# A change to a kernel

A Trainium2 kernel in raw Bass. Each change is traced through the code before it is run; then its result is given, and at the end why.

## The inputs

From the reference program:

~~~python
kernel_name = 'mk_decoder_postln_d1_seqx_r8_4ce92a'
~~~

The reference program's inputs, by name, type and shape:

~~~text
x: float32 [16, 64, 256]
ctx_512: float32 [16, 64, 64]
L0_attn_slope_rate: float32 [16, 1, 1]
L0_attn_w_qkv: float32 [256, 6144]
L0_attn_w_gate: float32 [256, 2048]
L0_attn_w_out: float32 [2048, 256]
L0_attn_rms_weight: float32 [2048]
L0_xattn_Wc: float32 [256, 256]
L0_xattn_bc: float32 [256]
L0_ffn_Wg: float32 [8, 256]
L0_ffn_w1: float32 [8, 704, 256]
L0_ffn_w3: float32 [8, 704, 256]
L0_ffn_w2: float32 [8, 256, 704]
~~~

## The kernel

This version passes the check below. Parts that the changes do not touch are left out, as marked.

~~~python
from contextlib import ExitStack
import concourse.bass as bass
import concourse.mybir as mybir
from concourse.alu_op_type import AluOpType as ALU
ACT = mybir.ActivationFunctionType
F32 = mybir.dt.float32
F32R = mybir.dt.float32r
I32 = mybir.dt.int32
U32 = mybir.dt.uint32
AX_X = mybir.AxisListType.X
P = 128
BATCHES, SEQ, HID = 16, 64, 256
T = BATCHES * SEQ
KT = HID // P
TT = T // P
H, D = 16, 128
HALF = 512
TH = HALF // P
PAIRS = H // 2
STEPS = 2 * H
GROUPS, HD = 4, 16
XH = GROUPS * 4
CTX = GROUPS * HD
ROWS = 32
NR = P // ROWS
E, INTER = 8, 704
ITILES = -(-INTER // P)
HB = INTER // 2
ITAIL = INTER - (ITILES - 1) * P
SLOTS = 4
MIN_TILES = 2 * T // P
MAX_TILES = MIN_TILES + E - 1
TABLE = MAX_TILES + 2
EPS_RMS = 1e-6
EPS_LN = 1e-5
def decoder_layer(nc, d):
    with ExitStack() as ctx:
        def sb(name, shape, dt=F32):
            return ctx.enter_context(nc.sbuf_tensor(name, shape, dt))
        def psum(name):
            return ctx.enter_context(nc.psum_tensor(name, [P, 512], F32))
        def sem(name):
            return ctx.enter_context(nc.semaphore(name))
        acc = sb("acc", [P, TT, HID])
        rms_w = sb("rms_w", [P, H])
        slope = sb("slope", [P, H])
        ident = sb("ident", [P, P])
        ones = sb("ones", [P, P])
        before = sb("before", [P, P])
# ... lines 50 to 77 left out
        base = sb("base", [P, E])
# ... lines 79 to 111 left out
        which = sb("which", [P, TABLE], I32)
# ... lines 113 to 117 left out
        x_sorted = nc.dram_tensor("x_sorted", (E * T, HID), F32, kind="Internal").ap()
        y_sorted = nc.dram_tensor("y_sorted", (E * T, HID), F32, kind="Internal").ap()
        rms_r = sb("rms_r", [P, TT])
        region = ExitStack()
        def early(name, shape, dt=F32):
            return region.enter_context(nc.sbuf_tensor(name, shape, dt))
        ctx_rows = early("ctx_rows", [P, BATCHES, CTX])
        x_raw = early("x_raw", [P, KT, T])
        xh = early("xh", [P, KT, T], F32R)
        xl = early("xl", [P, KT, T], F32R)
        wa_raw = [early(f"w{a}_raw", [P, KT, 3, D]) for a in range(2)]
        wv_raw = early("wv_raw", [P, KT, 2, D])
        wo_raw = early("wo_raw", [P, 2, HID])
        wa_h = [early(f"w{a}_h", [P, KT, 3, D], F32R) for a in range(2)]
        wa_l = [early(f"w{a}_l", [P, KT, 3, D], F32R) for a in range(2)]
        wv_h = early("wv_h", [P, KT, 2 * D], F32R)
        wv_l = early("wv_l", [P, KT, 2 * D], F32R)
        wo_s = early("wo_s", [P, 2, HID])
        wo_h = early("wo_h", [P, 2, HID], F32R)
        wo_l = early("wo_l", [P, 2, HID], F32R)
        dist = early("dist", [P, P])
        visible = early("visible", [P, P])
        decay = early("decay", [P, H, P])
        qT = [early(f"qT{i}", [P, HALF]) for i in range(2)]
        kT = [early(f"kT{i}", [P, HALF]) for i in range(2)]
        tg = [early(f"tg{i}", [P, HALF]) for i in range(2)]
        pT = [early(f"pT{i}", [P, HALF]) for i in range(2)]
        v_sb = [early(f"v{c}", [P, TH, 2, D]) for c in range(2)]
        go = [early(f"go{i}", [P, HALF]) for i in range(2)]
        go_h = [early(f"go{a}_h", [P, T], F32R) for a in range(2)]
        go_l = [early(f"go{a}_l", [P, T], F32R) for a in range(2)]
        o_sq = [early(f"o_sq{i}", [P, HALF]) for i in range(2)]
        sq_acc = early("sq_acc", [P, T])
        region.close()
        xt_rows = [sb(f"xt_rows{i}", [P, HID]) for i in range(2)]
        xtT = [sb(f"xtT{i}", [P, KT, P]) for i in range(2)]
# ... lines 154 to 156 left out
        y_rows = [sb(f"y_rows{i}", [P, HID]) for i in range(2)]
        y_got = [x_rows, sb("y_got1", [P, TT, HID])]
        st3 = sb("st3", [P, TT, 6])
        mv3 = sb("mv3", [P, TT, 2])
        rs3 = sb("rs3", [P, TT])
        w13 = sb("w13", [P, SLOTS, KT, 2 * INTER])
        w2 = sb("w2", [P, E, ITILES, HID])
        sc_all = ctx.enter_context(nc.psum_tensor("ps_qkgv", [P, NR, 512], F32))
        ps_q, ps_k, ps_g, ps_v = (sc_all[:, r, :] for r in range(NR))
        ps_s, ps_o, ps_y0, ps_y1 = (psum(n) for n in ("ps_s", "ps_o", "ps_y0", "ps_y1"))
        ps_y = [ps_y0, ps_y1]
        s_x = [sem(f"x{c}_loaded") for c in range(2)]
        s_slope = sem("slope_loaded")
        s_small = sem("small_loaded")
        s_wa = [sem(f"w{a}_loaded") for a in range(2)]
        s_wv = sem("wv_loaded")
        s_wo = sem("wo_loaded")
        s_xs = [sem(f"x{c}_split") for c in range(2)]
        s_dist = sem("dist_made")
        s_vis = sem("visible_made")
        s_arg_pre = sem("slope_negated")
        s_arg = sem("decay_arg")
        s_exp = sem("decay_exp")
        s_decay = sem("decay_made")
# ... lines 181 to 187 left out
        s_s, s_p, s_o, s_go, s_sq = sem("scores_done"), sem("p_ready"), sem("o_done"), sem("go_ready"), sem("o_squared")
# ... lines 189 to 225 left out
        s_ht, s_hT = sem("hidden_turned"), [sem(f"hiddenT_ready{i}") for i in range(2)]
        s_yd, s_yr = sem("outputs_done"), sem("y_copied")
        s_yst = [sem(f"y_stored{i}") for i in range(2)]
        s_ga = [[sem(f"gathered{k}_{t}") for t in range(TT)] for k in range(2)]
        s_c1, s_c2, s_c3, s_c4 = sem("added_first"), sem("added_second"), sem("bn3"), sem("mv3")
        s_e3, s_r3, s_x3 = sem("eps3"), sem("rstd3"), sem("x3_ready")
        ps_sc = [sc_all[:, r, :] for r in range(NR)]
        ps_pt = [ps_s, ps_o]
        ps_x1, ps_x = ps_y0, ps_y1
        block = ctx.enter_context(nc.Block())
        CROSS_STEPS = range(-4, TT + 2)
        def has(p):
            return 0 <= p < TT
        def expert_steps(eng, stage):
            last = eng.value_load(steps[0:1, 0:1], min_val=MIN_TILES - 6, max_val=MAX_TILES - 5) + 3
            even = eng.value_load(steps[0:1, 1:2], min_val=0, max_val=1)
            stage(-1, 1, False, True, False)
            stage(0, 0, True, True, False)
            stage(1, 1, True, True, True)
            stage(2, 0, True, True, True)
            with eng.Fori(3, last, 2) as i:
                stage(i, 1, True, True, True)
                stage(i + 1, 0, True, True, True)
            stage(last, 1, True, True, True)
            with eng.If(even > 0):
                stage(last + 1, 0, True, True, True)
                stage(last + 2, 1, True, False, True)
                stage(last + 3, 0, False, False, True)
            with eng.Else():
                stage(last + 1, 0, True, False, True)
                stage(last + 2, 1, False, False, True)
        def later(i, n):
            return i >= n if isinstance(i, int) else n <= 3
        def one(t, i):
            return t[0:1, i:i + 1] if isinstance(i, int) else t[0:1, bass.ds(i, 1)]
        @block.sync
        def _(sp):
            def load_pair(i, first):
# ... lines 264 to 274 left out
                sp.dma_start(wa_raw[1][:, :, :, :], d["wa"][2 * i + 1]).then_inc(s_wa[1], 16)
            sp.dma_start(slope[:, :], d["slope"].to_broadcast([P, H])).then_inc(s_slope, 16)
            for c in range(2):
                sp.dma_start(x_raw[:, :, c * HALF:(c + 1) * HALF],
# ... lines 279 to 283 left out
            for hh in range(2):
                sp.dma_start(ctx_rows[hh * SEQ:(hh + 1) * SEQ, :, :],
                             d["ctx"].rearrange("(b t) d -> t b d", t=SEQ)).then_inc(s_cl, 16)
            with sp.Fori(1, PAIRS) as i:
                load_pair(i, False)
# ... lines 289 to 298 left out
            sp.dma_start(wg[:, :, :], d["wgT"].rearrange("(k p) n -> p k n", p=P)).then_inc(s_wl, 16)
            sp.dma_start(bc[:, :], d["bc"].to_broadcast([P, HID])).then_inc(s_wl, 16)
            sp.wait_ge(s_zt, 1)
            for rows in (x_sorted, y_sorted):
                sp.dma_start(rows.rearrange("(p t) n -> p t n", p=P),
                             zero[:, None, :].to_broadcast([P, E * TT, HID])).then_inc(s_xz, 16)
            def load_w13(e):
                sp.dma_start(w13[:, e % SLOTS, :, :], d["w13"][e]).then_inc(s_w13, 16)
                sp.wait_ge(s_w13, 16 * (e + 1))
            def load_w2(e):
                sp.dma_start(w2[:, e, 0:ITILES - 1, :], d["w2a"][e]).then_inc(s_w2, 16)
                sp.dma_start(w2[0:ITAIL, e, ITILES - 1, :], d["w2b"][e]).then_inc(s_w2, 16)
# ... lines 311 to 323 left out
            for t0, t1 in ((0, TT // 2), (TT // 2, TT - 2), (TT - 2, TT)):
                sp.wait_ge(s_x3, t1)
                sp.dma_start(d["out"].rearrange("(t p) n -> p t n", p=P)[:, t0:t1, :],
                             acc[:, t0:t1, :]).then_inc(s_out, 16)
            sp.wait_ge(s_out, 48)
        @block.scalar
        def _(act):
            act.wait_ge(s_arg, 1)
            nc.scalar.activation(decay[:, :, :], decay[:, :, :], ACT.Exp).then_inc(s_exp, 1)
            def values(n_v, c, part, wait_free, it):
                act.wait_ge(s_pv, n_v + 1)
                if wait_free:
                    act.wait_ge(s_o, 4 * it - 1 + c)
                nc.scalar.activation(v_sb[c][:, 2 * part:2 * part + 2, :, :],
                                     ps_v[:, :].rearrange("p (j a e) -> p j a e", j=2, a=2),
                                     ACT.Silu).then_inc(s_v, 1)
            def high(s):
                a, c = s // 2, s % 2
                nc.scalar.activation(go_h[a][:, c * HALF:(c + 1) * HALF], go[s % 2][:, :], ACT.Copy).then_inc(s_gh, 1)
            def step(it, s, first):
                n = 4 * it + s
                par = s % 2
                act.wait_ge(s_pq, n + 1)
                if not (first and s < 2):
                    act.wait_ge(s_s, n - 1)
                nc.scalar.activation(qT[par][:, :], ps_q[:, :], ACT.Silu).then_inc(s_q, 1)
                if s < 2:
                    values(4 * it + 2 * s, s, 0, not first, it)
                act.wait_ge(s_pk, n + 1)
                nc.scalar.activation(kT[par][:, :], ps_k[:, :], ACT.Silu).then_inc(s_k, 1)
                if s < 2:
                    values(4 * it + 2 * s + 1, s, 1, False, it)
                if not (first and s == 0):
                    act.wait_ge(s_go, n)
                    if not (first and s < 3):
                        act.wait_ge(s_sqa, n - 2)
                    nc.scalar.activation(o_sq[1 - par][:, :], ps_o[:, :], ACT.Square).then_inc(s_sq, 1)
                    high((s - 1) % 4)
                act.wait_ge(s_pg, n + 1)
                nc.scalar.activation(tg[par][:, :], ps_g[:, :], ACT.Tanh, scale=0.5).then_inc(s_g, 1)
            for s in range(4):
                step(0, s, True)
            act.wait_ge(s_vz, 1)
            act.wait_ge(s_cl, 32)
            for hh in range(2):
                rows = slice(hh * SEQ, (hh + 1) * SEQ)
                nc.scalar.activation(v_all[rows, :, :, hh * HD:(hh + 1) * HD],
                                     ctx_rows[rows, :, :].rearrange("p b (g d) -> p b g d", g=GROUPS),
                                     ACT.Copy).then_inc(s_va, 1)
            with act.Fori(1, PAIRS) as it:
                for s in range(4):
                    step(it, s, False)
            act.wait_ge(s_go, STEPS)
            act.wait_ge(s_sqa, STEPS - 2)
            nc.scalar.activation(o_sq[(STEPS - 1) % 2][:, :], ps_o[:, :], ACT.Square).then_inc(s_sq, 1)
            high(3)
            def exponentials(q, f):
                act.wait_ge(s_sub, 2 * q + f + 1)
                if f == 0 and q >= 2:
                    act.wait_ge(s_pr, q - 1)
                for h in range(f * XH // 2, (f + 1) * XH // 2):
                    ins = nc.scalar.activation(prob[q % 2][:, h, :], prob[q % 2][:, h, :], ACT.Exp,
                                               accum_out=prob_sum[q % 2][:, h:h + 1])
                if f == 1:
                    ins.then_inc(s_pe, 1)
            for p in CROSS_STEPS:
                if has(p + 3):
# ... lines 391 to 393 left out
                    nc.scalar.activation(x1T[(p + 3) % 2][:, :, :].rearrange("p k t -> p (k t)"),
                                         ps_o[:, 0:HID], ACT.Copy, scale=HD ** -0.5).then_inc(s_x1T, 1)
                if has(p - 1):
                    act.wait_ge(s_x2t, p)
                    if p >= 2:
                        act.wait_ge(s_rt, p - 1)
                    nc.scalar.activation(x2T[:, :, :].rearrange("p k t -> p (k t)"),
                                         ps_s[:, 0:HID], ACT.Copy).then_inc(s_x2T, 1)
                if has(p):
                    act.wait_ge(s_xot, p + 1)
# ... lines 404 to 418 left out
            act.wait_ge(s_row, 1)
            def load_tile(r, par):
                act.dma_start(xt_rows[par][:, :], x_sorted[bass.ds(r, P), :]).then_inc(s_xt[par], 16)
            def row_at(i):
                return act.value_load(one(row, i), min_val=0, max_val=E * T - P)
# ... lines 424 to 428 left out
            nc.scalar.activation(ratio[:, :], ratio[:, :], ACT.Exp).then_inc(s_rexp, 1)
            def expert_stage(i, par, h, t, y):
                nxt = 1 - par
                if h and t:
# ... lines 433 to 454 left out
                if h:
                    act.wait_ge(s_ht, i + 1)
                    if later(i, 2):
                        act.wait_ge(s_yd, i - 1)
                    nc.scalar.activation(hidT[par][:, 0:4, :].rearrange("p k t -> p (k t)"), ps_s[:, :], ACT.Copy
                                         ).then_inc(s_hT[0], 1)
            expert_steps(act, expert_stage)
        @block.gpsimd
        def _(pool):
            nc.gpsimd.iota(dist[:, :], pattern=[[1, P]], base=0, channel_multiplier=-1,
                           allow_small_or_imprecise_dtypes=True).then_inc(s_dist, 1)
            nc.gpsimd.memset(visible[:, :], 1.0).then_inc(s_vis, 1)
            pool.wait_ge(s_vis, 1)
            nc.gpsimd.affine_select(out=visible[:, :], in_=visible[:, :], compare_op=ALU.is_ge, fill=0.0,
                                    base=0, pattern=[[1, P]], channel_multiplier=-1).then_inc(s_vis, 1)
            pool.wait_ge(s_vis, 2)
            nc.gpsimd.memset(visible[0:SEQ, SEQ:P], 0.0).then_inc(s_vis, 1)
            pool.wait_ge(s_dist, 1)
            pool.wait_ge(s_vis, 3)
            nc.gpsimd.tensor_tensor(dist[:, :], dist[:, :], visible[:, :], ALU.mult).then_inc(s_dist, 1)
            nc.gpsimd.memset(sq_acc[:, :], 0.0).then_inc(s_zero, 1)
            nc.gpsimd.memset(acc[:, :, :], 0.0).then_inc(s_zero, 1)
            nc.gpsimd.memset(k_all[:, :, :, :], 0.0).then_inc(s_kz, 1)
            nc.gpsimd.memset(v_all[:, :, :, :], 0.0).then_inc(s_vz, 1)
            pool.wait_ge(s_exp, 1)
            nc.gpsimd.tensor_tensor(decay[:, :, :], decay[:, :, :],
                                    visible[:, None, :].to_broadcast([P, H, P]), ALU.mult).then_inc(s_decay, 1)
            nc.gpsimd.memset(zero[:, :], 0.0).then_inc(s_zt, 1)
            nc.gpsimd.iota(numbers[:, :], pattern=[[1, TABLE]], base=0, channel_multiplier=0,
                           allow_small_or_imprecise_dtypes=True).then_inc(s_rc, 1)
            nc.gpsimd.iota(base[:, :], pattern=[[T, E]], base=0, channel_multiplier=0,
                           allow_small_or_imprecise_dtypes=True).then_inc(s_rc, 1)
            nc.gpsimd.memset(sofar[:, 0, :], 0.0).then_inc(s_rc, 1)
            nc.gpsimd.memset(ident[:, :], 0.0).then_inc(s_cm, 1)
            nc.gpsimd.memset(ones[:, :], 1.0).then_inc(s_cm, 1)
            nc.gpsimd.memset(mhalf[:, :], -0.5).then_inc(s_const, 1)
            nc.gpsimd.memset(eps_ln[:, :], EPS_LN).then_inc(s_const, 1)
            pool.wait_ge(s_cm, 2)
            nc.gpsimd.affine_select(out=ident[:, :], in_=ident[:, :], compare_op=ALU.not_equal, fill=1.0,
                                    base=0, pattern=[[-1, P]], channel_multiplier=1).then_inc(s_const, 1)
            nc.gpsimd.affine_select(out=before[:, :], in_=ones[:, :], compare_op=ALU.is_gt, fill=0.0,
                                    base=0, pattern=[[1, P]], channel_multiplier=-1).then_inc(s_const, 1)
            pool.wait_ge(s_zero, 1)
            def add_squares(n, s):
                c = s % 2
                half = sq_acc[:, c * HALF:(c + 1) * HALF]
                pool.wait_ge(s_sq, n + 1)
                if not isinstance(n, int) or n >= 2:
                    pool.wait_ge(s_sqa, n - 1)
                nc.gpsimd.tensor_tensor(half, half, o_sq[s % 2][:, :], ALU.add).then_inc(s_sqa, 1)
            for s in range(4):
                add_squares(s, s)
# ... lines 507 to 509 left out
            def inv_root(out, var, eps_ready, done, count, eps):
                if eps is not None:
                    nc.gpsimd.tensor_tensor(var, var, eps, ALU.add).then_inc(eps_ready, 1)
                    pool.wait_ge(eps_ready, count)
                nc.gpsimd.tensor_tensor(out, var, mhalf[:, 0:out.shape[1]], ALU.pow).then_inc(done, 1)
            pool.wait_ge(s_const, 4)
            pool.wait_ge(s_ms, 1)
# ... lines 517 to 519 left out
            def scatter(q):
# ... lines 521 to 528 left out
                pool.wait_ge(s_po2, 4 * q + 4)
                nc.gpsimd.tensor_copy(slot_of[:, q, :], pos_of[:, q, :, 0]).then_inc(s_slots, 1)
                pool.wait_ge(s_slots, q + 1)
                if q == 0:
                    pool.wait_ge(s_xz, 32)
                for k in range(2):
                    pool.indirect_dma_start(
                        out=x_sorted, out_offset=bass.IndirectOffsetOnAxis(ap=slot_of[:, q, k:k + 1], axis=0),
                        in_=x2[:, q, :], in_offset=None).then_inc(s_scat, 16)
            for p in CROSS_STEPS:
                if has(p + 3):
                    q = p + 3
                    pool.wait_ge(s_x1, q + 1)
                    nc.gpsimd.tensor_tensor(acc[:, q, :], x_rows[:, q, :], bc[:, :], ALU.add).then_inc(s_x1b, 1)
                if p == TT - 1:
                    scatter(p - 2)
# ... lines 545 to 553 left out
            def gather(k, t):
                pool.indirect_dma_start(out=y_got[k][:, t, :], out_offset=None, in_=y_sorted,
                                        in_offset=bass.IndirectOffsetOnAxis(ap=slot[k][:, t:t + 1], axis=0)
                                        ).then_inc(s_ga[k][t], 16)
            def stored(counts, nth):
                n = [pool.value_load(counts[0:1, par:par + 1], min_val=0, max_val=16 * MAX_TILES)
                     for par in range(2)]
                for par in range(2):
                    pool.wait_ge(s_yst[par], n[par])
                nc.gpsimd.tensor_tensor(seen[:, nth - 1:nth], ones[:, 0:1], ones[:, 0:1], ALU.add).then_inc(s_seen, 1)
                pool.wait_ge(s_seen, nth)
            pool.wait_ge(s_tab, 1)
            nc.gpsimd.tensor_tensor(seen[:, 0:1], ones[:, 0:1], ones[:, 0:1], ALU.add).then_inc(s_seen, 1)
            pool.wait_ge(s_ordered, 1)
            stored(stores_lo, 2)
# ... lines 569 to 573 left out
            for half in range(2):
                ts = slice(half * TT // 2, (half + 1) * TT // 2)
                pool.wait_ge(s_c4, (half + 1) * TT // 2)
                inv_root(rs3[:, ts], mv3[:, ts, 1], s_e3, s_r3, half + 1, eps_ln[:, :].to_broadcast([P, TT // 2]))
        @block.vector
        def _(dve):
            hi = [0]
            dve.wait_ge(s_slope, 16)
            nc.vector.tensor_scalar(slope[:, :], slope[:, :], -1.0, None, ALU.mult).then_inc(s_arg_pre, 1)
            dve.wait_ge(s_arg_pre, 1)
            dve.wait_ge(s_dist, 2)
            nc.vector.tensor_tensor(decay[:, :, :], dist[:, None, :].to_broadcast([P, H, P]),
                                    slope[:, :, None].to_broadcast([P, H, P]), ALU.mult).then_inc(s_arg, 1)
            def split_x(c, base):
                toks = slice(c * HALF, (c + 1) * HALF)
                dve.wait_ge(s_x[c], 16)
                nc.vector.tensor_copy(xh[:, :, toks], x_raw[:, :, toks]).then_inc(s_hi, 1)
                dve.wait_ge(s_hi, base)
                nc.vector.tensor_tensor(xl[:, :, toks], x_raw[:, :, toks], xh[:, :, toks],
                                        ALU.subtract).then_inc(s_xs[c], 1)
            def split_a(i, a, base):
                dve.wait_ge(s_wa[a], 16 * i + 16)
                nc.vector.tensor_copy(wa_h[a][:, :, :, :], wa_raw[a][:, :, :, :]).then_inc(s_hi, 1)
                dve.wait_ge(s_hi, base)
                nc.vector.tensor_tensor(wa_l[a][:, :, :, :], wa_raw[a][:, :, :, :], wa_h[a][:, :, :, :],
                                        ALU.subtract).then_inc(s_wasp[a], 1)
            def split_v(i, base):
                raw = wv_raw[:, :, :, :].rearrange("p k a e -> p k (a e)")
                dve.wait_ge(s_wv, 16 * i + 16)
                nc.vector.tensor_copy(wv_h[:, :, :], raw).then_inc(s_hi, 1)
                dve.wait_ge(s_hi, base)
                nc.vector.tensor_tensor(wv_l[:, :, :], raw, wv_h[:, :, :], ALU.subtract).then_inc(s_wvsp, 1)
            split_x(0, 1)
# ... lines 607 to 610 left out
            def mask(m, s, it_of, early):
                dve.wait_ge(s_s, m + 1)
                if isinstance(m, int) and m == 0:
                    dve.wait_ge(s_decay, 1)
                if not early:
                    dve.wait_ge(s_o, m - 1)
                a = s // 2
                head = decay[:, bass.ds(2 * it_of + a, 1), :] if not isinstance(it_of, int) \
                    else decay[:, 2 * it_of + a:2 * it_of + a + 1, :]
                nc.vector.tensor_tensor(pT[s % 2][:, :].rearrange("p (j i) -> p j i", j=TH),
                                        ps_s[:, :].rearrange("p (j i) -> p j i", j=TH),
                                        head.to_broadcast([P, TH, P]), ALU.mult).then_inc(s_p, 1)
            def gate(m, s):
                dve.wait_ge(s_o, m + 1)
                dve.wait_ge(s_g, m + 1)
                nc.vector.scalar_tensor_tensor(out=go[s % 2][:, :], in0=tg[s % 2][:, :],
                                               scalar=1.0, in1=ps_o[:, :], op0=ALU.add, op1=ALU.mult
                                               ).then_inc(s_go, 1)
            def low(m, s):
                a, c = s // 2, s % 2
                toks = slice(c * HALF, (c + 1) * HALF)
                dve.wait_ge(s_gh, m + 1)
                nc.vector.tensor_tensor(go_l[a][:, toks], go[s % 2][:, :], go_h[a][:, toks],
                                        ALU.subtract).then_inc(s_gl, 1)
            def add_out(i, c):
                for b in range(2):
                    dve.wait_ge(s_y[b], 2 * i + c + 1)
                    part = acc[:, TH * c + 2 * b:TH * c + 2 * b + 2, :].rearrange("p t n -> p (t n)")
                    nc.vector.tensor_tensor(part, part, ps_y[b][:, :], ALU.add).then_inc(s_ya[b], 1)
            def step(it, s, first):
                n = 4 * it + s
                last_it = it - 1 if s == 0 else it
                if not (first and s == 0):
                    mask(n - 1, (s - 1) % 4, last_it, first and s < 3)
                    if not (first and s == 1):
                        low(n - 2, (s - 2) % 4)
                if s == 0:
                    if not first:
                        dve.wait_ge(s_pg, n)
                    split_a(it, 1, 3 * it + 5)
                if not (first and s == 0):
                    if not first and s in (1, 2):
                        dve.wait_ge(s_y[1], 2 * it - 1 + s - 1)
                    gate(n - 1, (s - 1) % 4)
                if s < 2 and not first:
                    add_out(it - 1, s)
            def scale_out(it):
                dve.wait_ge(s_wo, 16 * it + 16)
                for a in range(2):
                    r = rms_w[:, 2 * it + a:2 * it + a + 1] if isinstance(it, int) \
                        else rms_w[:, bass.ds(2 * it + a, 1)]
                    ins = nc.vector.tensor_scalar(wo_s[:, a, :], wo_raw[:, a, :], r, 0.5, ALU.mult, ALU.mult)
                ins.then_inc(s_wos, 1)
                dve.wait_ge(s_wos, it + 1)
                nc.vector.tensor_copy(wo_h[:, :, :], wo_s[:, :, :]).then_inc(s_woh, 1)
                dve.wait_ge(s_woh, it + 1)
                nc.vector.tensor_tensor(wo_l[:, :, :], wo_s[:, :, :], wo_h[:, :, :], ALU.subtract).then_inc(s_wosp, 1)
# ... lines 668 to 700 left out
            for p in CROSS_STEPS:
# ... lines 702 to 720 left out
                if has(p):
# ... lines 722 to 725 left out
                    for b in range(2):
                        rows = slice(b * SEQ, (b + 1) * SEQ)
                        src = ps_x[:, :].rearrange("p (j b h d) -> p j b h d", b=2, h=2, d=HD)[rows, :, b, :, :]
                        tt(xo[rows, :].rearrange("p (j h d) -> p j h d", h=2, d=HD), src,
                           prec[rows, :].rearrange("p (j h) -> p j h", h=2)[:, :, :, None]
                           .to_broadcast([SEQ, XH // 2, 2, HD]), ALU.mult).then_inc(s_xo, 1)
                if has(p - 2):
                    q = p - 2
                    dve.wait_ge(s_cnt, q + 1)
                    tt(pos[:, q, :], ps_x1[:, E:2 * E], base[:, :], ALU.add).then_inc(s_pos, 1)
                if has(p + 2):
                    q = p + 2
# ... lines 738 to 740 left out
                    for f in range(2):
                        tt(prob[q % 2][:, 8 * f:8 * f + 8, :].rearrange("p (r h) t -> p r h t", r=NR),
                           sc_all[:, :, f * P:(f + 1) * P].rearrange("p r (h t) -> p r h t", h=2),
                           pmax[:, :].rearrange("p (r f h) -> p r f h", r=NR, f=2)[:, :, f, :, None]
                           .to_broadcast([P, NR, 2, SEQ]), ALU.subtract).then_inc(s_sub, 1)
                if has(p + 4):
                    q = p + 4
# ... lines 748 to 763 left out
                if has(p - 1):
# ... lines 765 to 774 left out
                    tt(pick[:, q, :, :], numbers[:, None, 0:E].to_broadcast([P, 2, E]),
                       chosen[:, q, :, None].to_broadcast([P, 2, E]), ALU.is_equal).then_inc(s_pk2, 1)
                    dve.wait_ge(s_pk2, q + 1)
                    tt(both[:, q, :], pick[:, q, 0, :], pick[:, q, 1, :], ALU.add).then_inc(s_both, 1)
# ... lines 779 to 781 left out
            def table_step(ins):
                made[0] += 1
                ins.then_inc(s_r, 1)
                dve.wait_ge(s_r, made[0])
            ts1 = nc.vector.tensor_scalar
            NT = TABLE
# ... lines 788 to 811 left out
            table_step(nc.vector.scalar_tensor_tensor(out=parity_f[:, :], in0=pairs_f[:, 0:1], scalar=-2.0,
                                                      in1=end[:, E - 1:E], op0=ALU.mult, op1=ALU.add))
            ts1(steps[:, 1:2], parity_f[:, :], 1.0, None, ALU.add).then_inc(s_row, 1)
            table_step(tred(expert[:, :], past[:, :, :], AX_X, ALU.add))
            table_step(ts1(wrap[:, :], expert[:, :], float(SLOTS), -float(SLOTS), ALU.is_ge, ALU.mult))
# ... lines 817 to 827 left out
            ts1(stores_all[:, 1:2], w_part[:, 1, 0:1], 16.0, None, ALU.mult)
            ts1(free_at[:, :], end[:, :], 1.0, None, ALU.add).then_inc(s_tab, 1)
            dve.wait_ge(s_po2, 4 * TT)
            tt(slot[0][:, :], pos_of[:, :, 0, 0], pos_of[:, :, 1, 0], ALU.min)
            tt(slot[1][:, :], pos_of[:, :, 0, 0], pos_of[:, :, 1, 0], ALU.max).then_inc(s_ordered, 1)
            steps_w = [0]
            def weight_step(ins):
                steps_w[0] += 1
                ins.then_inc(s_w, 1)
                dve.wait_ge(s_w, steps_w[0])
# ... lines 838 to 850 left out
            nc.vector.memset(counts[:, :], 0.0).then_inc(s_h[1], 1)
            def expert_stage(i, par, h, t, y):
                if h:
                    for c in range(2):
# ... lines 855 to 859 left out
                if y:
                    dve.wait_ge(s_yd, i)
                    if later(i, 3):
                        dve.wait_ge(s_yst[1 - par], 8 * (i - 1) if par else 8 * (i - 2))
                    nc.vector.tensor_copy(y_rows[1 - par][:, :], ps_x[:, 0:HID]).then_inc(s_yr, 1)
                if h:
                    dve.wait_ge(s_ht, i + 1)
                    if later(i, 2):
                        dve.wait_ge(s_yd, i - 1)
                    nc.vector.tensor_copy(hidT[par][:, 4, :], ps_o[:, 0:P])
                    nc.vector.tensor_copy(hidT[par][0:ITAIL, 5, :], ps_o[0:ITAIL, P:2 * P]).then_inc(s_hT[1], 1)
            expert_steps(dve, expert_stage)
            for t in range(TT):
# ... lines 873 to 890 left out
        def _(pe):
            mm = nc.tensor.matmul
            def keep_busy(n, out, by, moving):
                for _ in range(n):
                    mm(out, by, moving, start=True, stop=True)
            def project(bank, a, which, c, done):
                toks = slice(c * HALF, (c + 1) * HALF)
                passes = [(w, x, k) for w, x in ((wa_l[a], xh), (wa_h[a], xl), (wa_h[a], xh)) for k in range(KT)]
                for i, (w, x, k) in enumerate(passes):
                    ins = mm(bank[:, :], w[:, k, which, :], x[:, k, toks],
                             start=(i == 0), stop=(i == len(passes) - 1))
                ins.then_inc(done, 1)
            def values(n_v, c, part):
                if not isinstance(n_v, int) or n_v > 0:
                    pe.wait_ge(s_v, n_v)
                passes = [(x, w, k) for x, w in ((xh, wv_l), (xl, wv_h), (xh, wv_h)) for k in range(KT)]
                for j in range(2):
                    t0 = c * HALF + (2 * part + j) * P
                    for i, (x, w, k) in enumerate(passes):
                        ins = mm(ps_v[:, 2 * j * D:2 * (j + 1) * D], x[:, k, t0:t0 + P], w[:, k, :],
                                 start=(i == 0), stop=(i == len(passes) - 1))
                ins.then_inc(s_pv, 1)
            def scores(m, par):
                pe.wait_ge(s_q, m + 1)
                pe.wait_ge(s_k, m + 1)
                if not isinstance(m, int) or m > 0:
                    pe.wait_ge(s_p, m)
                for j in range(TH):
                    t = slice(j * P, (j + 1) * P)
                    ins = mm(ps_s[:, t], kT[par][:, t], qT[par][:, t], start=True, stop=True)
                ins.then_inc(s_s, 1)
            def attend(m, s, it_of):
                a, c = s // 2, s % 2
                pe.wait_ge(s_p, m + 1)
                pe.wait_ge(s_v, 4 * it_of + 2 * c + 2)
                if not isinstance(m, int) or m > 0:
                    pe.wait_ge(s_sq, m)
                for j in range(TH):
                    t = slice(j * P, (j + 1) * P)
                    ins = mm(ps_o[:, t], v_sb[c][:, j, a, :], pT[s % 2][:, t], start=True, stop=True)
                ins.then_inc(s_o, 1)
            def out_product(i, c):
                pe.wait_ge(s_gl, 4 * i + 3 + c)
                pe.wait_ge(s_wosp, i + 1)
                for b in range(2):
                    if not (isinstance(i, int) and i == 0 and c == 0):
                        pe.wait_ge(s_ya[b], 2 * i + c)
                    for t in range(2):
                        t0 = (TH * c + 2 * b + t) * P
                        passes = [(g[a], w, a) for g, w in ((go_l, wo_h), (go_h, wo_l), (go_h, wo_h))
                                  for a in range(2)]
                        for n, (g, w, a) in enumerate(passes):
                            ins = mm(ps_y[b][:, t * HID:(t + 1) * HID], g[:, t0:t0 + P], w[:, a, :],
                                     start=(n == 0), stop=(n == len(passes) - 1))
                    ins.then_inc(s_y[b], 1)
            def step(it, s, first):
                n = 4 * it + s
                a, c = s // 2, s % 2
                lag, lag_s, lag_it = n - 1, (s - 1) % 4, (it - 1 if s == 0 else it)
                started = not (first and s == 0)
                if c == 0:
                    pe.wait_ge(s_wasp[a], it + 1)
                if started:
                    pe.wait_ge(s_q, n)
                project(ps_q, a, 0, c, s_pq)
                if s == 0:
                    pe.wait_ge(s_wvsp, it + 1)
                if s < 2:
                    values(4 * it + 2 * s, c, 0)
                if started:
                    scores(lag, 1 - s % 2)
                    pe.wait_ge(s_k, n)
                project(ps_k, a, 1, c, s_pk)
                if s < 2:
                    values(4 * it + 2 * s + 1, c, 1)
                if started:
                    attend(lag, lag_s, lag_it)
                    pe.wait_ge(s_g, n)
                project(ps_g, a, 2, c, s_pg)
                if s < 2 and not first:
                    out_product(it - 1, s)
            pe.wait_ge(s_vis, 3)
            keep_busy(18, ps_s[:, 0:P], visible[:, :], visible[:, :])
            for s in range(4):
                if s < 2:
                    pe.wait_ge(s_xs[s], 1)
                step(0, s, True)
            with pe.Fori(1, PAIRS) as it:
                for s in range(4):
                    step(it, s, False)
            scores(STEPS - 1, 1)
            out_product(PAIRS - 1, 0)
            attend(STEPS - 1, 3, PAIRS - 1)
            pe.wait_ge(s_wl, 48)
            pe.wait_ge(s_const, 4)
            keep_busy(6, ps_q[:, 0:HID], ones[:, :], wc[:, 0, :])
            pe.wait_ge(s_sqa, STEPS)
            for t in range(TT):
                ins = mm(ps_q[:, t:t + 1], sq_acc[:, t * P:(t + 1) * P], ones[:, 0:1], start=True, stop=True)
            ins.then_inc(s_pms, 1)
            out_product(PAIRS - 1, 1)
            pe.wait_ge(s_sq, STEPS)
            pe.wait_ge(s_ya[0], 2 * PAIRS)
            keep_busy(4, ps_s[:, 0:HID], ones[:, :], wc[:, 0, :])
            def turn(bank, src, done, n=KT):
                for k in range(n):
                    ins = nc.tensor.transpose(bank[:, k * P:(k + 1) * P], src(k), ident[:, :])
                ins.then_inc(done, 1)
            for p in CROSS_STEPS:
# ... lines 1000 to 1055 left out
                if has(p - 2):
# ... lines 1057 to 1059 left out
                    if q == TT - 1:
                        pe.wait_ge(s_x2T, TT)
                        mm(ps_s[:, 0:E], ones[:, :], sofar[:, TT, :], start=True, stop=True).then_inc(s_tot, 1)
                    mm(ps_x1[:, E:2 * E], ones[:, :], sofar[:, q, :], start=True, stop=False)
                    mm(ps_x1[:, E:2 * E], before[:, :], both[:, q, :], start=False, stop=True).then_inc(s_cnt, 1)
                if has(p):
                    pe.wait_ge(s_x1T, min(p + 4, TT))
# ... lines 1067 to 1089 left out
            def weights_of(i):
                return (pe.value_load(one(need, i), min_val=16, max_val=16 * E),
                        pe.value_load(one(place, i), min_val=0, max_val=SLOTS - 1))
            first_weights = weights_of(0)
            def expert_stage(i, par, h, t, y):
                nxt = 1 - par
                if h:
# ... lines 1097 to 1109 left out
                if t:
                    pe.wait_ge(s_xt[nxt], 8 * (i + 3) if par else 8 * (i + 2))
                    if later(i, 0):
                        pe.wait_ge(s_tT, i + 1)
# ... lines 1114 to 1141 left out
def kernel(**inputs):
    import numpy as np
    import concourse.bacc as bacc
    from concourse.bass_utils import run_bass_kernel_spmd
    f = {k: np.ascontiguousarray(v) for k, v in inputs.items()}
    x = f["x"].reshape(T, HID)
    wqkv = f["L0_attn_w_qkv"].reshape(KT, P, 3, H, D)
    wgate = f["L0_attn_w_gate"].reshape(KT, P, 1, H, D)
    wqkg = np.concatenate([wqkv[:, :, 0:2], wgate], axis=2)
    arrays = {
        "xT": x.T,
        "x": x,
        "wa": wqkg.transpose(3, 1, 0, 2, 4),
        "wv": wqkv[:, :, 2].reshape(KT, P, PAIRS, 2, D).transpose(2, 1, 0, 3, 4),
        "wo": f["L0_attn_w_out"].reshape(PAIRS, 2, D, HID).transpose(0, 2, 1, 3),
        "ctx": f["ctx_512"].reshape(T, CTX),
        "ctxT": f["ctx_512"].reshape(T, CTX).T,
        "wcT": f["L0_xattn_Wc"].T,
        "bc": f["L0_xattn_bc"].reshape(1, HID),
        "wgT": f["L0_ffn_Wg"].T,
        "w13": np.stack([f["L0_ffn_w1"], f["L0_ffn_w3"]], 1).reshape(E, 2 * INTER, KT, P).transpose(0, 3, 2, 1),
        "w2a": f["L0_ffn_w2"].transpose(0, 2, 1)[:, :(ITILES - 1) * P].reshape(E, ITILES - 1, P, HID)
        .transpose(0, 2, 1, 3),
        "w2b": f["L0_ffn_w2"].transpose(0, 2, 1)[:, (ITILES - 1) * P:],
# ... lines 1166 to 1170 left out
    for name, a in arrays.items():
        a = np.ascontiguousarray(a)
        sent[f"in_{name}"] = a
        d[name] = nc.dram_tensor(f"in_{name}", a.shape, mybir.dt.from_np(a.dtype), kind="ExternalInput").ap()
    d["out"] = nc.dram_tensor("out_x", (T, HID), F32, kind="ExternalOutput").ap()
    decoder_layer(nc, d)
    got = run_bass_kernel_spmd(nc, [sent], core_ids=[0])
    return got.results[0]["out_x"].reshape(BATCHES, SEQ, HID)
~~~

## The check

Each version is built for the chip and then run in the instruction-level simulator with its race detector on. The run must end, and the outputs must be finite and agree with the reference within bounds. A version can fail by a data race, a semaphore race, a deadlock, NaN or inf, wrong values, a read of memory that it has not written, or a refusal by the build. The simulator fills memory that was never written with NaN and refuses most reads of bytes that still belong to an earlier tile.

## Change 1, to the kernel above

~~~diff
--- before.py
+++ after.py
@@ -135,13 +135,15 @@
         wo_s = early("wo_s", [P, 2, HID])
         wo_h = early("wo_h", [P, 2, HID], F32R)
         wo_l = early("wo_l", [P, 2, HID], F32R)
-        dist = early("dist", [P, P])
-        visible = early("visible", [P, P])
-        decay = early("decay", [P, H, P])
+        gap = early("gap", [P, P])
+        seen_by = early("seen_by", [P, P])
+        dist = early("dist", [P, SEQ])
+        visible = early("visible", [P, SEQ])
+        decay = early("decay", [P, H, SEQ])
         qT = [early(f"qT{i}", [P, HALF]) for i in range(2)]
         kT = [early(f"kT{i}", [P, HALF]) for i in range(2)]
         tg = [early(f"tg{i}", [P, HALF]) for i in range(2)]
-        pT = [early(f"pT{i}", [P, HALF]) for i in range(2)]
+        pT = [early(f"pT{i}", [P, TH * SEQ]) for i in range(2)]
         v_sb = [early(f"v{c}", [P, TH, 2, D]) for c in range(2)]
         go = [early(f"go{i}", [P, HALF]) for i in range(2)]
         go_h = [early(f"go{a}_h", [P, T], F32R) for a in range(2)]
@@ -163,7 +165,11 @@
         w2 = sb("w2", [P, E, ITILES, HID])
         sc_all = ctx.enter_context(nc.psum_tensor("ps_qkgv", [P, NR, 512], F32))
         ps_q, ps_k, ps_g, ps_v = (sc_all[:, r, :] for r in range(NR))
-        ps_s, ps_o, ps_y0, ps_y1 = (psum(n) for n in ("ps_s", "ps_o", "ps_y0", "ps_y1"))
+        ps_so = ctx.enter_context(nc.psum_tensor("ps_so", [P, 2, 512], F32))
+        ps_s, ps_o = ps_so[:, 0, :], ps_so[:, 1, :]
+        sc_at = TH * SEQ
+        o_of = ps_so[:, :, 0:sc_at]
+        ps_y0, ps_y1 = psum("ps_y0"), psum("ps_y1")
         ps_y = [ps_y0, ps_y1]
         s_x = [sem(f"x{c}_loaded") for c in range(2)]
         s_slope = sem("slope_loaded")
@@ -232,6 +238,8 @@
         ps_sc = [sc_all[:, r, :] for r in range(NR)]
         ps_pt = [ps_s, ps_o]
         ps_x1, ps_x = ps_y0, ps_y1
+        def by_bank(tile):
+            return tile[:, :].rearrange("p (b n) -> p b n", b=2)
         block = ctx.enter_context(nc.Block())
         CROSS_STEPS = range(-4, TT + 2)
         def has(p):
@@ -357,7 +365,7 @@
                     act.wait_ge(s_go, n)
                     if not (first and s < 3):
                         act.wait_ge(s_sqa, n - 2)
-                    nc.scalar.activation(o_sq[1 - par][:, :], ps_o[:, :], ACT.Square).then_inc(s_sq, 1)
+                    nc.scalar.activation(by_bank(o_sq[1 - par]), o_of, ACT.Square).then_inc(s_sq, 1)
                     high((s - 1) % 4)
                 act.wait_ge(s_pg, n + 1)
                 nc.scalar.activation(tg[par][:, :], ps_g[:, :], ACT.Tanh, scale=0.5).then_inc(s_g, 1)
@@ -375,7 +383,7 @@
                     step(it, s, False)
             act.wait_ge(s_go, STEPS)
             act.wait_ge(s_sqa, STEPS - 2)
-            nc.scalar.activation(o_sq[(STEPS - 1) % 2][:, :], ps_o[:, :], ACT.Square).then_inc(s_sq, 1)
+            nc.scalar.activation(by_bank(o_sq[(STEPS - 1) % 2]), o_of, ACT.Square).then_inc(s_sq, 1)
             high(3)
             def exponentials(q, f):
                 act.wait_ge(s_sub, 2 * q + f + 1)
@@ -461,24 +469,28 @@
             expert_steps(act, expert_stage)
         @block.gpsimd
         def _(pool):
-            nc.gpsimd.iota(dist[:, :], pattern=[[1, P]], base=0, channel_multiplier=-1,
+            nc.gpsimd.iota(gap[:, :], pattern=[[1, P]], base=0, channel_multiplier=-1,
                            allow_small_or_imprecise_dtypes=True).then_inc(s_dist, 1)
-            nc.gpsimd.memset(visible[:, :], 1.0).then_inc(s_vis, 1)
+            nc.gpsimd.memset(seen_by[:, :], 1.0).then_inc(s_vis, 1)
             pool.wait_ge(s_vis, 1)
-            nc.gpsimd.affine_select(out=visible[:, :], in_=visible[:, :], compare_op=ALU.is_ge, fill=0.0,
+            nc.gpsimd.affine_select(out=seen_by[:, :], in_=seen_by[:, :], compare_op=ALU.is_ge, fill=0.0,
                                     base=0, pattern=[[1, P]], channel_multiplier=-1).then_inc(s_vis, 1)
+            pool.wait_ge(s_dist, 1)
             pool.wait_ge(s_vis, 2)
-            nc.gpsimd.memset(visible[0:SEQ, SEQ:P], 0.0).then_inc(s_vis, 1)
-            pool.wait_ge(s_dist, 1)
-            pool.wait_ge(s_vis, 3)
-            nc.gpsimd.tensor_tensor(dist[:, :], dist[:, :], visible[:, :], ALU.mult).then_inc(s_dist, 1)
+            for b in range(2):
+                own = slice(b * SEQ, (b + 1) * SEQ)
+                nc.gpsimd.tensor_tensor(dist[own, :], gap[own, own], seen_by[own, own], ALU.mult).then_inc(s_dist, 1)
+            for b in range(2):
+                own = slice(b * SEQ, (b + 1) * SEQ)
+                nc.gpsimd.tensor_copy(visible[own, :], seen_by[own, own]).then_inc(s_vis, 1)
             nc.gpsimd.memset(sq_acc[:, :], 0.0).then_inc(s_zero, 1)
             nc.gpsimd.memset(acc[:, :, :], 0.0).then_inc(s_zero, 1)
             nc.gpsimd.memset(k_all[:, :, :, :], 0.0).then_inc(s_kz, 1)
             nc.gpsimd.memset(v_all[:, :, :, :], 0.0).then_inc(s_vz, 1)
             pool.wait_ge(s_exp, 1)
+            pool.wait_ge(s_vis, 4)
             nc.gpsimd.tensor_tensor(decay[:, :, :], decay[:, :, :],
-                                    visible[:, None, :].to_broadcast([P, H, P]), ALU.mult).then_inc(s_decay, 1)
+                                    visible[:, None, :].to_broadcast([P, H, SEQ]), ALU.mult).then_inc(s_decay, 1)
             nc.gpsimd.memset(zero[:, :], 0.0).then_inc(s_zt, 1)
             nc.gpsimd.iota(numbers[:, :], pattern=[[1, TABLE]], base=0, channel_multiplier=0,
                            allow_small_or_imprecise_dtypes=True).then_inc(s_rc, 1)
@@ -581,9 +593,9 @@
             dve.wait_ge(s_slope, 16)
             nc.vector.tensor_scalar(slope[:, :], slope[:, :], -1.0, None, ALU.mult).then_inc(s_arg_pre, 1)
             dve.wait_ge(s_arg_pre, 1)
-            dve.wait_ge(s_dist, 2)
-            nc.vector.tensor_tensor(decay[:, :, :], dist[:, None, :].to_broadcast([P, H, P]),
-                                    slope[:, :, None].to_broadcast([P, H, P]), ALU.mult).then_inc(s_arg, 1)
+            dve.wait_ge(s_dist, 3)
+            nc.vector.tensor_tensor(decay[:, :, :], dist[:, None, :].to_broadcast([P, H, SEQ]),
+                                    slope[:, :, None].to_broadcast([P, H, SEQ]), ALU.mult).then_inc(s_arg, 1)
             def split_x(c, base):
                 toks = slice(c * HALF, (c + 1) * HALF)
                 dve.wait_ge(s_x[c], 16)
@@ -618,13 +630,13 @@
                 head = decay[:, bass.ds(2 * it_of + a, 1), :] if not isinstance(it_of, int) \
                     else decay[:, 2 * it_of + a:2 * it_of + a + 1, :]
                 nc.vector.tensor_tensor(pT[s % 2][:, :].rearrange("p (j i) -> p j i", j=TH),
-                                        ps_s[:, :].rearrange("p (j i) -> p j i", j=TH),
-                                        head.to_broadcast([P, TH, P]), ALU.mult).then_inc(s_p, 1)
+                                        ps_s[:, sc_at:].rearrange("p (j i) -> p j i", j=TH),
+                                        head.to_broadcast([P, TH, SEQ]), ALU.mult).then_inc(s_p, 1)
             def gate(m, s):
                 dve.wait_ge(s_o, m + 1)
                 dve.wait_ge(s_g, m + 1)
-                nc.vector.scalar_tensor_tensor(out=go[s % 2][:, :], in0=tg[s % 2][:, :],
-                                               scalar=1.0, in1=ps_o[:, :], op0=ALU.add, op1=ALU.mult
+                nc.vector.scalar_tensor_tensor(out=by_bank(go[s % 2]), in0=by_bank(tg[s % 2]),
+                                               scalar=1.0, in1=o_of, op0=ALU.add, op1=ALU.mult
                                                ).then_inc(s_go, 1)
             def low(m, s):
                 a, c = s // 2, s % 2
@@ -905,29 +917,31 @@
                     pe.wait_ge(s_v, n_v)
                 passes = [(x, w, k) for x, w in ((xh, wv_l), (xl, wv_h), (xh, wv_h)) for k in range(KT)]
                 for j in range(2):
-                    t0 = c * HALF + (2 * part + j) * P
                     for i, (x, w, k) in enumerate(passes):
-                        ins = mm(ps_v[:, 2 * j * D:2 * (j + 1) * D], x[:, k, t0:t0 + P], w[:, k, :],
+                        two = x[:, k, c * HALF:(c + 1) * HALF].rearrange("p (b j t) -> p j b t", b=2, j=TH)
+                        ins = mm(ps_v[:, 2 * j * D:2 * (j + 1) * D], two[:, 2 * part + j, :, :], w[:, k, :],
                                  start=(i == 0), stop=(i == len(passes) - 1))
                 ins.then_inc(s_pv, 1)
             def scores(m, par):
                 pe.wait_ge(s_q, m + 1)
                 pe.wait_ge(s_k, m + 1)
                 if not isinstance(m, int) or m > 0:
-                    pe.wait_ge(s_p, m)
+                    pe.wait_ge(s_go, m)
+                    pe.wait_ge(s_sq, m)
                 for j in range(TH):
-                    t = slice(j * P, (j + 1) * P)
-                    ins = mm(ps_s[:, t], kT[par][:, t], qT[par][:, t], start=True, stop=True)
+                    for b in range(2):
+                        t = slice((TH * b + j) * SEQ, (TH * b + j + 1) * SEQ)
+                        ins = mm(ps_s[b * SEQ:(b + 1) * SEQ, sc_at + j * SEQ:sc_at + (j + 1) * SEQ],
+                                 kT[par][:, t], qT[par][:, t], start=True, stop=True)
                 ins.then_inc(s_s, 1)
             def attend(m, s, it_of):
                 a, c = s // 2, s % 2
                 pe.wait_ge(s_p, m + 1)
                 pe.wait_ge(s_v, 4 * it_of + 2 * c + 2)
-                if not isinstance(m, int) or m > 0:
-                    pe.wait_ge(s_sq, m)
                 for j in range(TH):
-                    t = slice(j * P, (j + 1) * P)
-                    ins = mm(ps_o[:, t], v_sb[c][:, j, a, :], pT[s % 2][:, t], start=True, stop=True)
+                    for b in range(2):
+                        own, t = slice(b * SEQ, (b + 1) * SEQ), slice(j * SEQ, (j + 1) * SEQ)
+                        ins = mm(ps_so[:, b, t], v_sb[c][own, j, a, :], pT[s % 2][own, t], start=True, stop=True)
                 ins.then_inc(s_o, 1)
             def out_product(i, c):
                 pe.wait_ge(s_gl, 4 * i + 3 + c)
@@ -969,8 +983,8 @@
                 project(ps_g, a, 2, c, s_pg)
                 if s < 2 and not first:
                     out_product(it - 1, s)
-            pe.wait_ge(s_vis, 3)
-            keep_busy(18, ps_s[:, 0:P], visible[:, :], visible[:, :])
+            pe.wait_ge(s_vis, 2)
+            keep_busy(18, ps_s[:, 0:P], seen_by[:, :], seen_by[:, :])
             for s in range(4):
                 if s < 2:
                     pe.wait_ge(s_xs[s], 1)
~~~

### Trace

1. Hunks in order.
- Early SBUF: `gap`, `seen_by` [128,128] are new. `dist`, `visible` become [128,64], `decay` [128,16,64], and each `pT` [128,256].
- PSUM: `ps_s` and `ps_o` become the two banks of `ps_so`. `sc_at` = 256, and `o_of` is columns 0..255 of both banks. `by_bank` splits 512 columns in two.
- ACT: both Square calls read `o_of`.
- Pool: the mask is built in `gap`/`seen_by`, then cut into `dist`/`visible`. `s_dist` reaches 3 and `s_vis` reaches 4.
- DVE: `s_dist` wait is 3, `mask` reads `ps_s[:, 256:]`, `gate` reads `o_of`.
- PE: `values` regroups tokens. `scores` waits on `s_go` and `s_sq` in place of `s_p`, with outputs of 64 partitions. `attend` loses its `s_sq` wait and contracts over 64. The warm-up uses `seen_by` after `s_vis` 2.

2. Pool start. The iota gives `s_dist` 1; memset and affine_select give `s_vis` 1 and 2, with a wait between them. Both are awaited before the two products (`s_dist` 2, 3) and copies (`s_vis` 3, 4). Can a wait be met by another increment? `s_vis` 2 cannot, since increments 3 and 4 are issued only after the pool's own wait for 2. `s_dist` 3 and `s_vis` 4 are full counts. `seen_by` is never written after 2, so PE's read is unopposed. The removed `s_vis` 3 wait guarded the dropped off-diagonal memset.

3. Mask contents. For b=1, partition 64+k and column i take `gap[64+k, 64+i]` = i-k and visibility i≥k. All 128 partitions of `dist` and `visible` are written by the two halves. DVE multiplies by the negated slope, ACT exponentiates after `s_arg`, and Pool multiplies after `s_exp` and `s_vis` 4. A hidden pair gets exp(0)·0 = 0. The shapes [128,16,64] agree throughout.

4. Token order. `"p (b j t) -> p j b t"` on 512 columns makes t = 64. For c=0, j=1, partition 0 is token 64 and partition 64 is token 320. The stationary operand has 2·64 = 128 columns, the innermost run has unit step, and its partitions still come from dim 0. `scores` for b=1, j=1 uses columns (4+1)·64 = 320..383. The two agree. Its output is partitions 64..127, columns 320..383 of `ps_s`. The last, b=1, j=3, uses tokens 448..511 and bank columns 448..511. So the 256 score columns are written on all 128 partitions before `mask`.

5. `attend` for b=1, j=3: stationary `v_sb[c][64:128, 3, a, :]`, moving `pT[64:128, 192:256]`, output bank 1 columns 192..255. Both inputs start at partition 64, a legal row tile. `by_bank` maps bank b, column j·64+t to b·256+j·64+t, the token order of step 4. `tg` and `go` keep it, so the gate and `out_product` pair correctly.

6. Do two PE writes collide? In `scores`, the halves differ in column tile and share one bank, which the Trainium skill's PSUM page permits on disjoint partitions. In `attend` the halves are different row tiles, which must not share a bank at one time; `ps_so[:, b, t]` gives each its own bank. `scores` contracts over all 128 rows, so against the following attends it is no disjoint row tile, and `attend` also waits `s_p` m+1, which needs `s_s` m+1.

7. Do start flags lose data? Every matmul here is start and stop, so nothing accumulates. A start in `attend` clears bits of bank 0 and not data, and the scores were already consumed by `mask`.

8. Bank 0 now holds scores and half the outputs; who meets there? `mask(m)` reads after `s_s` m+1. `attend(m)` writes after `s_p` m+1. `gate(m)` reads both banks after `s_o` m+1. Square(m) waits `s_go` m+1, so ACT and DVE do not overlap. `scores(m+1)` waits `s_go` m+1 and `s_sq` m+1. The ring is closed: `mask(m+1)` cannot meet Square(m), because `scores(m+1)` stands between them. For m=0 nothing earlier needs guarding. The dropped `s_p` wait is covered by `s_go` m: `gate(m-1)` follows `attend(m-1)`, which followed `mask(m-1)`. The dropped `s_sq` m in `attend(m)` stands in the preceding `scores(m)`.

9. `pT` reuse: `mask(2)` waits `s_o` 1, so `attend(0)` finished with slot 0. At s=1 and s=2 of the first pair, `early` is true for m=0,1 only: m=n-1 with s<3. That is the first use of each slot.

10. Can the tighter waits form a cycle? First trip: PE step 1 runs `scores(0)` and `attend(0)`; DVE step 1 does `mask(0)`, `gate(0)`; ACT step 1 does Square(0). PE step 2 then needs `s_go` 1 and `s_sq` 1 for `scores(1)`. `gate(0)` needs `s_g` 1, from PE step 0's `ps_g`. Square(0) needs `s_pq` 2 and `s_pk` 2, from PE step 1. No cycle.

11. Middle trip, it=3. PE step 13 runs `scores(12)`, needing `s_go` 12 (`gate(11)`, DVE step 12) and `s_sq` 12 (ACT step 12). DVE step 12 needs `scores(11)` and `attend(11)` from PE step 12, `s_pg` 12 from PE step 11, and the weight load behind `split_a(3,1)`. That load's guard in `load_pair` is left out. At s=1, `gate(12)` waits `s_y[1]` 5: `out_product(2,0)` ends PE step 12, before `scores(13)`. At s=2, `gate(13)` waits 6, from the end of PE step 13, before `scores(14)` in step 15. `out_product(2,1)` waits `s_gl` 12, `low(11)` in DVE step 13 behind `mask(12)`, whose scores ran earlier in PE step 13. It resolves.

12. Last trip: `scores(31)` waits `s_go` 31 and `s_sq` 31, given by `gate(30)` and Square(30) in step 31. `out_product(7,0)` needs `s_gl` 31, `low(30)`; the DVE tail is left out. `attend(31)` then produces `s_o` 32. `keep_busy(4, ps_s...)` writes bank 0, which Square(31) now reads. `pe.wait_ge(s_sq, STEPS)` precedes it and covers `gate(31)` too. The earlier `keep_busy(6, ps_q...)` is another bank.

13. Operands. Square reads [128,2,256] across two PSUM banks; the advanced-details page says one instruction may read several. `scalar_tensor_tensor` has one PSUM tensor input, within the VectorE limit. Pool touches SBUF only. PSUM banks are 4+2+1+1 = 8.

14. SBUF. Growth is 1024 bytes against savings of 512+4096+2048, so early shrinks by 5632 bytes. Space is no issue, but later tensors (`w13`, `w2`, others) overlay this region from an unchanged base. `qT` moves from 70656 to 67072 after the region base, and `v0` from 87040 to 81408. The guards on the weight loads are in omitted lines (311–323), as are tensor sizes at 154–156. Whether an early load now lands on a live moved tile stays open.

15. Weighing. No printed line gives a fault. The riskiest new access is Square and `gate` reading bank 0, which the scores also use; `pe.wait_ge(s_go, m)` with `pe.wait_ge(s_sq, m)` closes it. The remainder is the overlay of step 14, which would show as a race. The forecast is a pass.

Verdict before the run: it passes the check (chance of passing: 81 in 100).

### Result

The version was refused by the build.

~~~text
AssertionError: matmul: the stationary operand (lhsT) lowers to [[2048, 128], [256, 2], [1, 64]], which must be a [K, M] pattern with exactly one free dimension (got 3 dims including the partition dim); slice or rearrange lhsT so its free dims merge (the compiler back end: "RHS AP can only have one free dimension")
  line 902, in decoder_layer: @block.tensor
  line 991, in _: step(0, s, True)
  line 973, in step: values(4 * it + 2 * s, c, 0)
  line 922, in values: ins = mm(ps_v[:, 2 * j * D:2 * (j + 1) * D], two[:, 2 * part + j, :, :], w[:, k, :],
~~~

## Trying a fix

The message refuses `two[:, 2 * part + j, :, :]` as lhsT: `[2048, 128]` is the partition dim, while `[256, 2]` and `[1, 64]` are two free dims. The change regrouped each 512-token half as (b j t), so one value tile joins tokens j·64 and 256 + j·64. Those 64-column runs lie 256 elements apart and cannot merge, yet a stationary operand may have one free dim only. Step 4 accepted this pattern. The repair must supply 128 adjacent tokens and keep scores, gate and Square in agreement. Tile j therefore takes tokens 128j to 128j + 127 again, and `scores` uses token block 2j + b. `attend` keeps its separate banks. Bank b, column 64j + t, then means token (2j + b)·64 + t, so both Squares and the gate run once per bank through a strided view. Splitting `values` by b instead would put float32r outputs at partition 64. The other printed stationary operands already have one free dim.

~~~diff
--- before.py
+++ after.py
@@ -169,5 +169,6 @@
         ps_s, ps_o = ps_so[:, 0, :], ps_so[:, 1, :]
         sc_at = TH * SEQ
-        o_of = ps_so[:, :, 0:sc_at]
+        def o_of(b):
+            return ps_so[:, b, 0:sc_at].rearrange("p (j n) -> p j n", j=TH)
         ps_y0, ps_y1 = psum("ps_y0"), psum("ps_y1")
         ps_y = [ps_y0, ps_y1]
@@ -239,6 +240,6 @@
         ps_pt = [ps_s, ps_o]
         ps_x1, ps_x = ps_y0, ps_y1
-        def by_bank(tile):
-            return tile[:, :].rearrange("p (b n) -> p b n", b=2)
+        def by_bank(tile, b):
+            return tile[:, :].rearrange("p (j b n) -> p j b n", j=TH, b=2)[:, :, b, :]
         block = ctx.enter_context(nc.Block())
         CROSS_STEPS = range(-4, TT + 2)
@@ -366,5 +367,7 @@
                     if not (first and s < 3):
                         act.wait_ge(s_sqa, n - 2)
-                    nc.scalar.activation(by_bank(o_sq[1 - par]), o_of, ACT.Square).then_inc(s_sq, 1)
+                    for b in range(2):
+                        ins = nc.scalar.activation(by_bank(o_sq[1 - par], b), o_of(b), ACT.Square)
+                    ins.then_inc(s_sq, 1)
                     high((s - 1) % 4)
                 act.wait_ge(s_pg, n + 1)
@@ -384,5 +387,7 @@
             act.wait_ge(s_go, STEPS)
             act.wait_ge(s_sqa, STEPS - 2)
-            nc.scalar.activation(by_bank(o_sq[(STEPS - 1) % 2]), o_of, ACT.Square).then_inc(s_sq, 1)
+            for b in range(2):
+                ins = nc.scalar.activation(by_bank(o_sq[(STEPS - 1) % 2], b), o_of(b), ACT.Square)
+            ins.then_inc(s_sq, 1)
             high(3)
             def exponentials(q, f):
@@ -636,7 +641,8 @@
                 dve.wait_ge(s_o, m + 1)
                 dve.wait_ge(s_g, m + 1)
-                nc.vector.scalar_tensor_tensor(out=by_bank(go[s % 2]), in0=by_bank(tg[s % 2]),
-                                               scalar=1.0, in1=o_of, op0=ALU.add, op1=ALU.mult
-                                               ).then_inc(s_go, 1)
+                for b in range(2):
+                    ins = nc.vector.scalar_tensor_tensor(out=by_bank(go[s % 2], b), in0=by_bank(tg[s % 2], b),
+                                                         scalar=1.0, in1=o_of(b), op0=ALU.add, op1=ALU.mult)
+                ins.then_inc(s_go, 1)
             def low(m, s):
                 a, c = s // 2, s % 2
@@ -918,7 +924,7 @@
                 passes = [(x, w, k) for x, w in ((xh, wv_l), (xl, wv_h), (xh, wv_h)) for k in range(KT)]
                 for j in range(2):
+                    t0 = c * HALF + (2 * part + j) * P
                     for i, (x, w, k) in enumerate(passes):
-                        two = x[:, k, c * HALF:(c + 1) * HALF].rearrange("p (b j t) -> p j b t", b=2, j=TH)
-                        ins = mm(ps_v[:, 2 * j * D:2 * (j + 1) * D], two[:, 2 * part + j, :, :], w[:, k, :],
+                        ins = mm(ps_v[:, 2 * j * D:2 * (j + 1) * D], x[:, k, t0:t0 + P], w[:, k, :],
                                  start=(i == 0), stop=(i == len(passes) - 1))
                 ins.then_inc(s_pv, 1)
@@ -931,5 +937,5 @@
                 for j in range(TH):
                     for b in range(2):
-                        t = slice((TH * b + j) * SEQ, (TH * b + j + 1) * SEQ)
+                        t = slice((2 * j + b) * SEQ, (2 * j + b + 1) * SEQ)
                         ins = mm(ps_s[b * SEQ:(b + 1) * SEQ, sc_at + j * SEQ:sc_at + (j + 1) * SEQ],
                                  kT[par][:, t], qT[par][:, t], start=True, stop=True)
~~~

Every value matmul again has one 128-column free run, and its token order matches scores, gate and Square. Each split pair increments once, on its later instruction, so all counts stay, as the existing pairs in `scale_out` do. SBUF and PSUM totals do not change. The new risk is the interleaved writes of each pair. A second fault may still be hidden: the 64-row tiles, the two engines in bank 0, or the overlay whose load guards are left out. Chance of passing: 77 in 100.

The patched version failed with a data race.

~~~text
RaceCondition: Serialization hazard (Pool instruction with Q7 core 0 writing SBUF partitions 64-79 then Pool instruction with Q7 core 4 writing SBUF partitions 64-79): the earlier instruction is Pool instruction #12 and engine Pool is only synchronized with Pool instructions through #8 when the current instruction issues; two Q7 cores both reading, or both writing, the same 16 SBUF partitions at the same time can corrupt data and hang the Pool engine (seen on trn2 hardware). Make the Pool engine wait for the earlier instruction's completion before it issues the current one.
Earlier instruction:
I-1105 :  PL TensorCopy out=[dt.float32@visible_set+4096:[[64, 64], [1, 64]]] in=[dt.float32@seen_by_set+8256:[[128, 64], [1, 64]]]  update:S[visible_made]++1
Current instruction:
I-1106 :  PL Memset out=[dt.float32@sq_acc_set:[[1024, 128], [1, 1024]]] mode=Const constant=0  update:S[sums_zeroed]++1
~~~

### A second try, on top of the first

The first fault is gone: the build now accepts the kernel. The new message shows another fault of the change, which the refusal hid. Pool #12 is the b=1 `tensor_copy` into `visible[64:128]`. Its Q7 cores are counted from start partition 64, so core 0 serves partitions 64-79. The next instruction, `memset(sq_acc[:, :])`, starts at partition 0, so there core 4 serves 64-79. Pool's last waits, `s_dist` 1 and `s_vis` 2, cover instructions through #8 only, and `s_vis` 4 is awaited after four memsets. The b=1 product into `dist` uses the same shifted cores and is equally unawaited. The repair must complete both shifted instructions before the first full-height one. So `s_dist` 3 and `s_vis` 4 are awaited before the `sq_acc` memset. The b=0 copy between them touches only partitions 0-63.

~~~diff
--- before.py
+++ after.py
@@ -489,4 +489,6 @@
                 own = slice(b * SEQ, (b + 1) * SEQ)
                 nc.gpsimd.tensor_copy(visible[own, :], seen_by[own, own]).then_inc(s_vis, 1)
+            pool.wait_ge(s_dist, 3)
+            pool.wait_ge(s_vis, 4)
             nc.gpsimd.memset(sq_acc[:, :], 0.0).then_inc(s_zero, 1)
             nc.gpsimd.memset(acc[:, :, :], 0.0).then_inc(s_zero, 1)
~~~

Both counts are full totals supplied by earlier Pool instructions, so the waits bring no cycle, and every shifted Pool access is complete before cores 4 to 7 return to partitions 64-127. No other printed Pool compute instruction starts above partition 0. The run stopped early in the Pool stream, so later parts remain untested: the split gate and Square, the row tiles in `attend`, and the SBUF overlay with its left-out guards. Those hold back the odds. Chance of passing: 77 in 100.

The patched version passed the check.

The run confirms a legal stationary operand and a Pool order the checker accepts; no chip ran the patched version. Both faults are cured. The first try's "must supply 128 adjacent tokens" asked more than the build's message does: that asks for one free dimension, which adjacent columns are one way to give. The pairing of sequences j and j+4 is given up for adjacent ones, and each Square and gate becomes two instructions. The later `pool.wait_ge(s_vis, 4)` is now redundant. `pool.wait_ge(s_dist, 3)` was not tested apart from the `s_vis` wait.

## Why change 1 failed

The first fault is decided by the rule in the build's message: lhsT has exactly one free dimension. Two free dims such as these merge only when the outer step equals the inner step times the inner count; the earlier `x[:, k, t0:t0 + P]` is one contiguous run.

The second fault has its own rule. A Pool compute instruction counts its Q7 cores from the start partition of its operand, and the Trainium skill's GPSIMD page says that consecutive Pool instructions are no barrier between cores. Before the change all printed Pool compute instructions here started at partition 0, so each group of 16 partitions kept its core. The `own` slices for b=1 ended that.

On a chip. The build refuses this version, so no program exists and nothing reaches a chip.

The trace in hindsight. Step 4 went wrong. It says "The stationary operand has 2·64 = 128 columns, the innermost run has unit step, and its partitions still come from dim 0." Each clause is true, but together they do not make the operand legal: the step did not ask whether b and t merge. The rearrangement was the new kind of operand to question, yet step 13, headed "Operands", left out the matmul operands.

Step 2 looked at the Pool waits for counts met by the wrong increment and for PE's read of `seen_by`. It did not ask which Q7 core serves a partition when an output starts at partition 64, nor what follows the b=1 copy. Step 15's "No printed line gives a fault" is false, for both faults stand in printed lines. It then named Square and `gate` in bank 0 as the riskiest new access and expected the remainder to lie in the SBUF overlay.

To carry over. When a change regroups the columns of a matmul's stationary operand, write out its [step, count] pairs and check that the free dims merge into one (outer step = inner step times inner count). When it moves the start partition of a Pool compute instruction, look for Pool instructions that reach the same partitions from another start, both reading or both writing them, and put a completion wait or an explicit drain between them.
